# A change to a kernel

A Trainium2 kernel in Tile for eight cores. Each change is traced through the code before it is run; then its result is given, and at the end why.

## The inputs

From the reference program:

~~~python
kernel_name = 'mk_hybrid_d1_jaxref_r4_97bbbd'
~~~

The reference program's inputs, by name, type and shape, before any split over the cores:

~~~text
L0_attn_a_x: bfloat16 [4, 1024, 256]
L0_attn_a_w_qkv: bfloat16 [256, 768]
L0_attn_a_b_qkv: bfloat16 [768]
L0_attn_a_w_out: bfloat16 [256, 256]
L0_attn_a_b_out: bfloat16 [256]
L0_attn_b_log_dt: bfloat16 [256]
L0_attn_b_A_real_log: bfloat16 [256, 64]
L0_attn_b_A_imag: bfloat16 [256, 64]
L0_attn_b_C_real: bfloat16 [256, 64]
L0_attn_b_C_imag: bfloat16 [256, 64]
L0_attn_b_D: bfloat16 [256]
L0_attn_b_W_out: bfloat16 [256, 512]
L0_attn_b_b_out: bfloat16 [512]
L0_ffn_w_gate: bfloat16 [704, 256]
L0_ffn_w_up: bfloat16 [704, 256]
L0_ffn_w_down: bfloat16 [256, 704]
~~~

## The kernel

This version passes the check below.

~~~python
import math
import concourse.bass as bass
import concourse.tile as tile
from concourse import mybir
F32 = mybir.dt.float32
BF = mybir.dt.bfloat16
I16 = mybir.dt.int16
I32 = mybir.dt.int32
A = mybir.AluOpType
ACT = mybir.ActivationFunctionType
AX = mybir.AxisListType
GROUPS = [list(range(8))]
NEG = -1.0e30
TWO_PI = 6.2831845
def input_shard_spec():
    return {"L0_ffn_w_down": (("core_a", "core_b", "hbm"), None)}
class K:
    pass
def quant(nc, pool, src, P, nb, tag, eng, split=1):
    am = pool.tile([P, nb], F32, name=tag + "_am", tag=tag + "_am")
    nc.vector.tensor_reduce(am[:], src.rearrange("p j b -> p b j"), axis=AX.X, op=A.max, apply_absolute_value=True)
    yield
    sb = pool.tile([P, nb], BF, name=tag + "_sb", tag=tag + "_sb")
    nc.vector.tensor_scalar(sb[:], am[:], 1.0 / 6.0, 1e-12, A.mult, A.max)
    yield
    rb = pool.tile([P, nb], BF, name=tag + "_rb", tag=tag + "_rb")
    nc.vector.reciprocal(rb[:], sb[:])
    yield
    xn = pool.tile([P, 16, nb], BF, name=tag + "_xn", tag=tag + "_xn")
    eng[0].tensor_tensor(xn[:], src, rb[:].unsqueeze(1).to_broadcast([P, 16, nb]), A.mult)
    yield
    c = pool.tile([P, 16, nb], BF, name=tag + "_c", tag=tag + "_c")
    nc.vector.tensor_scalar(c[:].bitcast(I16), xn[:].bitcast(I16), 0x7F80, None, A.bitwise_and)
    yield
    nc.vector.tensor_scalar(c[:], c[:], 1.0, 96.0, A.max, A.mult)
    yield
    t = pool.tile([P, 16, nb], BF, name=tag + "_t", tag=tag + "_t")
    eng[1].tensor_tensor(t[:], xn[:], c[:], A.add)
    yield
    eng[2].tensor_tensor(xn[:], t[:], c[:], A.subtract)
    yield
    if split > 1:
        n = nb // split
        o = pool.tile([P, split, 16, n], BF, name=tag + "_o", tag=tag + "_o")
        eng[3].tensor_tensor(o[:].rearrange("p i j b -> p j i b"), xn[:].rearrange("p j (i b) -> p j i b", i=split), sb[:].rearrange("p (i b) -> p i b", i=split).unsqueeze(1).to_broadcast([P, 16, split, n]), A.mult)
        yield
        return o
    eng[3].tensor_tensor(t[:], xn[:], sb[:].unsqueeze(1).to_broadcast([P, 16, nb]), A.mult)
    yield
    return t
def rsqrt_dve(nc, pool, y, v, P, n, tag):
    nc.vector.tensor_scalar(y.bitcast(I32), v.bitcast(I32), -0.5, 1597463007.0, A.mult, A.add)
    t = pool.tile([P, n], F32, name=tag + "_nt", tag=tag + "_nt")
    for _ in range(3):
        nc.vector.tensor_tensor(t[:], y, y, A.mult)
        nc.vector.tensor_tensor(t[:], t[:], v, A.mult)
        nc.vector.tensor_scalar(t[:], t[:], -0.5, 1.5, A.mult, A.add)
        nc.vector.tensor_tensor(y, y, t[:], A.mult)
def weave(*gens):
    gens = list(gens)
    while gens:
        for g in list(gens):
            if next(g, g) is g:
                gens.remove(g)
            else:
                yield
def drain(g):
    while True:
        try:
            next(g)
        except StopIteration as e:
            return e.value
def moments(nc, k, pool, src, tag):
    st = pool.tile([128, 6], F32, name=tag + "_st", tag=tag + "_st")
    nc.vector.bn_stats(st[:], src)
    yield
    mv = pool.tile([128, 2], F32, name=tag + "_mv", tag=tag + "_mv", bufs=4)
    nc.vector.bn_aggr(mv[:], st[:])
    yield
    ve = pool.tile([128, 1], F32, name=tag + "_ve", tag=tag + "_ve")
    nc.vector.tensor_scalar(ve[:], mv[:, 1:2], 1e-5, None, A.add)
    yield
    rs = pool.tile([128, 1], F32, name=tag + "_rs", tag=tag + "_rs", bufs=4)
    nc.gpsimd.tensor_tensor(rs[:], ve[:], k.mhalf[:], A.pow)
    return mv, rs
def normalise(nc, pool, src, out, mv, rs, tag):
    nb = pool.tile([128, 1], F32, name=tag + "_nb", tag=tag + "_nb")
    nc.vector.scalar_tensor_tensor(nb[:], mv[:, 0:1], -1.0, rs[:], A.mult, A.mult)
    nc.scalar.activation(out, src, ACT.Identity, bias=nb[:], scale=rs[:])
class Ffn:
    def __init__(self, nc, k, wk, xs, tanh, add, tail):
        self.nc, self.k, self.wk, self.xs, self.tanh, self.add, self.tail = nc, k, wk, xs, tanh, add, tail
        self.mv, self.rs, self.xl, self.q, self.qT, self.h, self.hq, self.hqt, self.o, self.hT = ({} for _ in range(10))
    def ln1(self, c):
        if c > 3:
            return
        self.mv[c], self.rs[c] = yield from moments(self.nc, self.k, self.wk, self.xs[c], "ln")
    def ln2(self, c):
        if c > 3:
            return
        self.xl[c] = self.wk.tile([128, 16, 16], BF, name="xl", tag="xl")
        normalise(self.nc, self.wk, self.xs[c], self.xl[c][:].rearrange("p j b -> p b j"), self.mv.pop(c), self.rs.pop(c), "ln")
    def qx(self, c):
        if c > 3:
            return
        V = self.nc.vector
        self.q[c] = yield from quant(self.nc, self.wk, self.xl.pop(c)[:], 128, 16, "qx", (V, V, V, V))
    def b1(self, c):
        if c > 3:
            return
        nc, k, wk = self.nc, self.k, self.wk
        q = self.q.pop(c)
        trp = k.ps.tile([128, 2, 128], BF, name="trp", tag="tr")
        for kc in range(2):
            nc.tensor.transpose(trp[:, kc, :], q[:].rearrange("p j b -> p (j b)")[:, kc * 128:(kc + 1) * 128], k.ident[:])
        self.qT[c] = wk.tile([128, 2, 128], BF, name="qT", tag="qT")
        nc.scalar.copy(self.qT[c][:], trp[:])
    def b2(self, c, half, now=True):
        if c > 3:
            return lambda: None
        nc, k, wk = self.nc, self.k, self.wk
        G = nc.gpsimd
        qT = self.qT[c]
        if half == 0:
            self.h[c] = wk.tile([128, 16, 44], BF, name="h", tag="h")
        hf = self.h[c][:].rearrange("p j b -> p (j b)")
        sl = slice(half * 352, half * 352 + 352)
        g = k.ps.tile([128, 512], F32, name="g", tag="gu")
        u = k.ps.tile([128, 512], F32, name="u", tag="gu")
        for i, o in enumerate((g, u)):
            for kc in range(2):
                a0 = (kc * 2 + i) * 88
                nc.tensor.matmul(o[:, :352], qT[:, kc, :], k.wrec[:, half * 4:half * 4 + 4, a0:a0 + 88], start=kc == 0, stop=kc == 1)
        us = wk.tile([128, 352], BF, name="usb", tag="usb", bufs=4)
        if self.tanh:
            th = wk.tile([128, 352], F32, name="thf", tag="thf", bufs=2)
            nc.scalar.activation(th[:], g[:, :352], ACT.Tanh, scale=0.5)
            nc.scalar.activation(us[:], u[:, :352], ACT.Copy, scale=0.5)
        else:
            sg = wk.tile([128, 352], BF, name="sg", tag="gsb", bufs=2)
            nc.scalar.activation(sg[:], g[:, :352], ACT.Silu)
            nc.scalar.copy(us[:], u[:, :352])
        def mul():
            if self.tanh:
                o = wk.tile([128, 352], BF, name="sgf", tag="gsb", bufs=2)
                nc.vector.scalar_tensor_tensor(o[:], th[:], 1.0, g[:, :352], A.add, A.mult)
            else:
                o = sg
            G.tensor_tensor(hf[:, sl], o[:], us[:], A.mult)
        if now:
            mul()
        return mul
    def c(self, c):
        V, G = self.nc.vector, self.nc.gpsimd
        self.qT.pop(c)
        self.hqt[c] = yield from quant(self.nc, self.wk, self.h.pop(c)[:], 128, 44, "qh", (V, V, V, G if c < 3 else V))
    def d1(self, c):
        if c < 0:
            return
        nc, k, wk = self.nc, self.k, self.wk
        hqf = self.hqt.pop(c)[:].rearrange("p j b -> p (j b)")
        trh = k.ps.tile([128, 6, 128], BF, name="trh", tag="trh")
        for i in range(6):
            a = min(i * 128, 576)
            nc.tensor.transpose(trh[:, i, :], hqf[:, a:a + 128], k.ident[:])
        hT = wk.tile([128, 6, 128], BF, name="hT", tag="hT")
        nc.scalar.copy(hT[:], trh[:])
        self.hT[c] = hT
    def d2(self, c):
        if c < 0:
            return
        nc, k, wk = self.nc, self.k, self.wk
        hT = self.hT.pop(c)
        self.o[c] = o = k.ps.tile([128, 256], F32, name="o", tag="o")
        for i in range(6):
            nc.tensor.matmul(o[:], hT[:, i, :], k.drec[:, :, i * 32:i * 32 + 32], start=i == 0, stop=i == 5)
    def e1(self, c):
        if c >= 0:
            yield from self.add(c, self.o.pop(c))
    def e2(self, c):
        if c >= 0:
            self.tail(c)
    def loop(self):
        for c in range(4):
            self.ln2(c + 2)
            h, l, x = self.c(c), self.ln1(c + 3), self.qx(c + 2)
            for _ in range(4):
                next(h)
                next(l, None)
            drain(l)
            self.d1(c - 1)
            self.e2(c - 2)
            self.b2(c + 1, 0)
            self.d2(c - 1)
            mul = self.b2(c + 1, 1, False)
            for i in range(4):
                next(h)
                next(x, None)
                if i == 1 and self.tanh:
                    mul()
            drain(h)
            if not self.tanh:
                mul()
            drain(weave(self.e1(c - 1), x))
            self.b1(c + 2)
        sp = self.k.ps.tile([128, 512], F32, name="sp2", tag="gu")
        for _ in range(6):
            self.nc.tensor.matmul(sp[:], self.k.ident[:], self.k.wrec[:, 0:2, 0:256], start=True, stop=True, skip_group_check=True)
        self.d1(3)
        self.e2(2)
        self.d2(3)
        drain(self.e1(3))
        self.e2(3)
def s4_load(nc, k, ins, pw, pid):
    k.ld = pw.tile([32, 1], BF, name="ld")
    k.raw = pw.tile([32, 4, 64], BF, name="raw")
    k.drow = k.pk.tile([1, 32], BF, name="drow")
    q = nc.sync
    for kk in range(2):
        rows = bass.ds(pid * 16 + 128 * kk, 16)
        ps_ = slice(16 * kk, 16 * kk + 16)
        q.dma_start(k.ld[ps_, :], ins["L0_attn_b_log_dt"][rows].unsqueeze(1))
        q.dma_start(k.drow[:, ps_], ins["L0_attn_b_D"][rows].unsqueeze(0))
        for i, n in enumerate(("A_real_log", "A_imag", "C_real", "C_imag")):
            q.dma_start(k.raw[ps_, i, :], ins["L0_attn_b_" + n][rows, :])
def s4_prep_exp(nc, k, pw):
    k.dt = pw.tile([32, 1], F32, name="dt")
    nc.scalar.activation(k.dt[:], k.ld[:], ACT.Exp)
    k.ar = pw.tile([32, 64], F32, name="ar")
    nc.scalar.activation(k.ar[:], k.raw[:, 0, :], ACT.Exp)
def s4_prep(nc, k, pw):
    raw, dt, ar = k.raw, k.dt, k.ar
    D = nc.vector
    ai = pw.tile([32, 64], F32, name="ai")
    ex = pw.tile([32, 2, 64], F32, name="ex")
    k.mag = mag = pw.tile([32, 2, 64], F32, name="mag")
    k.ph = ph = pw.tile([32, 4, 64], F32, name="ph")
    tmp = pw.tile([32, 4, 64], F32, name="tmp")
    MG = 12582912.0
    k.inv = pw.tile([32, 64], F32, name="inv")
    sq = pw.tile([32, 64], F32, name="sq")
    D.tensor_copy(ai[:], raw[:, 1, :])
    D.tensor_scalar(ar[:], ar[:], -1.0, None, A.mult)
    D.tensor_scalar(ph[:, 0, :], ai[:], dt[:], 1.0 / (2 * math.pi), A.mult, A.mult)
    D.tensor_scalar(ex[:, 0, :], ar[:], dt[:], None, A.mult)
    D.tensor_scalar(tmp[:, 0, :], ph[:, 0, :], MG, -MG, A.add, A.add)
    D.tensor_scalar(ex[:, 1, :], ex[:, 0, :], 32.0, None, A.mult)
    D.tensor_tensor(ph[:, 0, :], ph[:, 0, :], tmp[:, 0, :], A.subtract)
    nc.scalar.activation(mag[:], ex[:], ACT.Exp)
    D.tensor_tensor(k.inv[:], ar[:], ar[:], A.mult)
    D.tensor_scalar(ph[:, 2, :], ph[:, 0, :], 32.0, None, A.mult)
    D.tensor_scalar(ph[:, 1, :], ph[:, 0, :], 0.25, None, A.add)
    D.tensor_tensor(sq[:], ai[:], ai[:], A.mult)
    D.tensor_scalar(ph[:, 3, :], ph[:, 2, :], 0.25, None, A.add)
    D.tensor_scalar(tmp[:, 1:3, :], ph[:, 1:3, :], MG, -MG, A.add, A.add)
    D.tensor_tensor(sq[:], sq[:], k.inv[:], A.add)
    D.tensor_scalar(tmp[:, 3, :], ph[:, 3, :], MG, -MG, A.add, A.add)
    D.tensor_tensor(ph[:, 1:4, :], ph[:, 1:4, :], tmp[:, 1:4, :], A.subtract)
    D.tensor_scalar(sq[:], sq[:], 0.5, None, A.mult)
    D.reciprocal(k.inv[:], sq[:])
    k.sn = pw.tile([32, 4, 64], F32, name="sn")
    k.sv = (ar, ai, mag, k.sn)
def s4_prep1(nc, k, pw):
    V = nc.gpsimd
    raw = k.raw
    ar, ai, mag, sn = k.sv
    S = pw.tile([32, 4, 128], F32, name="S")
    er = pw.tile([32, 2, 64], F32, name="er")
    V.tensor_tensor(er[:, 0, :], mag[:, 0, :], sn[:, 1, :], A.mult)
    V.tensor_tensor(er[:, 1, :], mag[:, 0, :], sn[:, 0, :], A.mult)
    em = pw.tile([32, 64], F32, name="em")
    V.tensor_scalar(em[:], er[:, 0, :], -1.0, None, A.add)
    T = [pw.tile([32, 64], F32, name=f"ct{i}") for i in range(6)]
    def cmul(o_r, o_i, xr, xi, yr, yi, conj):
        V.tensor_tensor(T[0][:], xr, yr, A.mult)
        V.tensor_tensor(T[1][:], xi, yi, A.mult)
        V.tensor_tensor(o_r, T[0][:], T[1][:], A.add if conj else A.subtract)
        V.tensor_tensor(T[0][:], xi, yr, A.mult)
        V.tensor_tensor(T[1][:], xr, yi, A.mult)
        V.tensor_tensor(o_i, T[0][:], T[1][:], A.subtract if conj else A.add)
    cmul(T[2][:], T[3][:], raw[:, 2, :], raw[:, 3, :], em[:], er[:, 1, :], False)
    cmul(T[4][:], T[5][:], T[2][:], T[3][:], ar[:], ai[:], True)
    V.tensor_tensor(S[:, 2, 64:128], T[4][:], k.inv[:], A.mult)
    V.tensor_tensor(S[:, 3, 64:128], T[5][:], k.inv[:], A.mult)
    V.tensor_copy(S[:, 0, 0:64], er[:, 0, :])
    V.tensor_scalar(S[:, 1, 0:64], er[:, 1, :], -1.0, None, A.mult)
    V.tensor_tensor(S[:, 0, 64:128], mag[:, 1, :], sn[:, 3, :], A.mult)
    V.tensor_tensor(S[:, 1, 64:128], mag[:, 1, :], sn[:, 2, :], A.mult)
    V.memset(S[:, 2, 0:64], 1.0)
    V.memset(S[:, 3, 0:64], 0.0)
    k.S = S
def s4_prep2(nc, k, pw, ps):
    D, V, S, drow = nc.vector, nc.gpsimd, k.S, k.drow
    tp = ps.tile([128, 4, 32], F32, name="tp", tag="o")
    for i in range(4):
        nc.tensor.transpose(tp[:, i, :], S[:, i, :], k.identf[:])
    w = pw.tile([128, 2, 32], F32, name="w")
    D.tensor_copy(w[:], tp[:, 0:2, :])
    yield
    TR = pw.tile([128, 32, 32], F32, name="TR")
    TI = pw.tile([128, 32, 32], F32, name="TI")
    D.tensor_copy(TR[:, 31, :], tp[:, 2, :])
    yield
    D.tensor_copy(TI[:, 31, :], tp[:, 3, :])
    yield
    t1 = [pw.tile([128, 16, 32], F32, name=f"t1{i}") for i in range(2)]
    t2 = [pw.tile([128, 16, 32], F32, name=f"t2{i}") for i in range(2)]
    TB = k.pk.tile([128, 2, 32, 32], BF, name="TB")
    ws = [w]
    for s in range(4):
        cur = ws[s]
        nw = pw.tile([128, 2, 32], F32, name=f"w{s}")
        a = pw.tile([128, 2, 32], F32, name=f"wa{s}")
        D.tensor_tensor(a[:], cur[:], cur[:], A.mult)
        yield
        D.scalar_tensor_tensor(nw[:, 1, :], cur[:, 0, :], 2.0, cur[:, 1, :], A.mult, A.mult)
        yield
        D.tensor_tensor(nw[:, 0, :], a[:, 0, :], a[:, 1, :], A.subtract)
        yield
        ws.append(nw)
    for s in range(5):
        if s == 3:
            yield
        if s == 4:
            D.tensor_copy(TB[:, 0, 16:], TR[:, 16:, :])
            yield
        m = 1 << s
        wr = ws[s][:, 0, :].unsqueeze(1).to_broadcast([128, m, 32])
        wi = ws[s][:, 1, :].unsqueeze(1).to_broadcast([128, m, 32])
        src, dst = slice(32 - m, 32), slice(32 - 2 * m, 32 - m)
        for i, (T, a1, a2, op) in enumerate(((TR, wr, wi, A.subtract), (TI, wi, wr, A.add))):
            e = D if s >= 3 and i == 0 else V
            e.tensor_tensor(t1[i][:, :m, :], TR[:, src, :], a1, A.mult)
            if e is D:
                yield
            e.tensor_tensor(t2[i][:, :m, :], TI[:, src, :], a2, A.mult)
            if e is D:
                yield
            e.tensor_tensor(T[:, dst, :] if s < 4 else TB[:, i, 0:16, :], t1[i][:, :m, :], t2[i][:, :m, :], op)
            if e is D:
                yield
    D.tensor_copy(TB[:, 1, 16:], TI[:, 16:, :])
    yield
    k.PB = k.pk.tile([128, 32, 32], BF, name="PB")
    k.QB = k.pk.tile([128, 32, 32], BF, name="QB")
    for i in range(2):
        nc.sync.dma_start(k.QB[i * 64:i * 64 + 64], TB[0:64, i])
        nc.sync.dma_start(k.PB[i * 64:i * 64 + 64], TB[64:128, i])
def s4_constants(nc, k, pw):
    D, kd, drow = nc.gpsimd, k.kd, k.drow
    zz = pw.tile([32, 128], BF, name="zz")
    D.memset(zz[:], 0.0)
    nc.sync.dma_start(kd[:, 1024:1152], zz[:])
    dz = pw.tile([1, 32, 32], BF, name="dz")
    D.memset(dz[:], 0.0)
    D.tensor_copy(dz[:, :, 31], drow[:])
    e31 = pw.tile([1, 32], BF, name="e31")
    D.memset(e31[:], 0.0)
    D.memset(e31[:, 31:32], 1.0)
    k.dz, k.e31 = dz, e31
def s4_kernel(nc, k, pw, ps):
    D = nc.vector
    PB, QB = k.PB, k.QB
    kd = k.kd
    dz, e31 = k.dz, k.e31
    ksb = pw.tile([32, 32, 32], BF, name="ksb")
    for hh in range(2):
        kp = ps.tile([32, 16, 32], F32, name="kp", tag="o")
        hs = slice(hh * 16, hh * 16 + 16)
        for j in range(16):
            h = hh * 16 + j
            nc.tensor.matmul(kp[:, j, :], PB[:, :, h], QB[:, :, h], start=j == 0, stop=False, skip_group_check=True)
        nc.tensor.matmul(kp[:], e31[:], dz[:, hs, :], start=False, stop=True, skip_group_check=True)
        nc.scalar.copy(ksb[:, hs, :], kp[:])
        nc.sync.dma_start(kd[hs, 0:1024].rearrange("h (a b) -> a h b", a=32), ksb[:, hs, :])
    base = kd[:, :]
    for q in range(8):
        src = bass.AP(base.tensor, base.offset + q * 4 * 1152, [[1, 128], [1152, 4], [1, 1024]])
        nc.sync.dma_start(k.G[:, q * 4:q * 4 + 4, :], src)
def ffn_weights(nc, k, pw, wgu, wd):
    D, g = nc.vector, nc.gpsimd
    wp = pw.tile([88, 16, 32], BF, name="wp")
    D.tensor_copy(wp[:].rearrange("p j (i b) -> p i j b", i=2), wgu[:].rearrange("p i (b j) -> p i j b", j=16))
    yield
    k.qw = yield from quant(nc, pw, wp[:], 88, 32, "qw", (D, D, D, D), split=2)
def ffn_weights_d(nc, k, pw, wgu, wd):
    D, g = nc.vector, nc.gpsimd
    wdp = pw.tile([32, 16, 44], BF, name="wdp")
    D.tensor_copy(wdp[:], wd[:].rearrange("p (b j) -> p j b", j=16))
    yield
    k.qd = yield from quant(nc, pw, wdp[:], 32, 44, "qd", (D, D, D, D))
    k.dsend = pw.tile([128, 6, 32], BF, name="dsend")
    g.memset(k.dsend[:], 0.0)
    yield
def ffn_weights_send(nc, tc, k, pw, ps):
    wsend, dsend = pw.tile([128, 2, 2, 88], BF, name="wsend"), k.dsend
    tp = ps.tile([128, 4, 128], BF, name="wtp", tag="tr")
    for i in range(2):
        for kc in range(2):
            nc.tensor.transpose(tp[:, kc * 2 + i, :88], k.qw[:, i].rearrange("p j b -> p (j b)")[:, kc * 128:kc * 128 + 128], k.ident[:88, :88])
    nc.scalar.copy(wsend[:].rearrange("p a b c -> p (a b) c"), tp[:, :, :88])
    qf = k.qd[:].rearrange("p j b -> p (j b)")
    tp = ps.tile([128, 6, 32], BF, name="dtp", tag="o")
    for i in range(6):
        a = min(i * 128, 576)
        nc.tensor.transpose(tp[:, i, :], qf[:, a:a + 128], k.ident[:32, :32])
    nc.scalar.copy(dsend[:, 0:5, :], tp[:, 0:5, :])
    nc.scalar.copy(dsend[64:, 5, :], tp[64:, 5, :])
    wrec, drec = k.wrec, k.drec
    cm = tc.collective(replica_groups=GROUPS, shared_outs=[wrec[:], drec[:]], sems=2)
    cc = cm.__enter__()
    cc.remote_dma_broadcast_einops(wrec[:], wsend[:].rearrange("p a b c -> p (a b c)"), remote_sem=cc.sems[0], repeat="R p f -> S p R f")
    cc.remote_dma_broadcast_einops(drec[:], dsend[:].rearrange("p a b -> p (a b)"), remote_sem=cc.sems[1], repeat="R p f -> S p R f")
    def arrive():
        cc.wait_inc(cc.sems[0], 16, acquire=[wrec[:]])
        cc.wait_inc(cc.sems[1], 16, acquire=[drec[:]])
        cm.__exit__(None, None, None)
    return arrive
def attention_front(nc, k, at, ps, xb, xh, w, prep):
    D, g = nc.vector, nc.gpsimd
    ident = k.ident
    mv = at.tile([128, 5, 2], F32, name="l1mv")
    D.memset(mv[:, 4, :], 1.0)
    for c in range(5):
        P = 128 if c < 4 else 64
        st = at.tile([128, 6], F32, name="l1st", tag="l1st", bufs=5)
        D.bn_stats(st[:P, :], xb[:, c, :] if c < 4 else xh[:])
        D.bn_aggr(mv[:P, c, :], st[:P, :])
    ve = at.tile([128, 5], F32, name="l1ve")
    rs = at.tile([128, 5], F32, name="l1rs")
    D.tensor_scalar(ve[:], mv[:, :, 1], 1e-5, None, A.add)
    g.tensor_tensor(rs[:], ve[:], k.mhalf[:].to_broadcast([128, 5]), A.pow)
    xnT = at.tile([128, 2, 576], BF, name="xnT")
    s4_prep_exp(nc, k, k.pw)
    for c in range(5):
        P = 128 if c < 4 else 64
        xn = at.tile([128, 256], BF, name="xn", tag="xn", bufs=5)
        D.tensor_scalar(xn[:P, :], xb[:, c, :] if c < 4 else xh[:], mv[:P, c, 0:1], rs[:P, c:c + 1], A.subtract, A.mult)
        tp = ps.tile([128, 2, 128], BF, name="xtp", tag="big")
        for kc in range(2):
            nc.tensor.transpose(tp[:, kc, :P], xn[:P, kc * 128:kc * 128 + 128], ident[:P, :P])
        if c < 4:
            nc.scalar.copy(xnT[:, :, 32 + c * 128:160 + c * 128], tp[:])
        else:
            nc.scalar.copy(xnT[:, :, 0:32], tp[:, :, 0:32])
            nc.scalar.copy(xnT[:, :, 544:576], tp[:, :, 32:64])
    s4_prep(nc, k, k.pw)
    k.spin(2)
    QT = at.tile([128, 2, 512], BF, name="QT")
    KT = at.tile([128, 2, 576], BF, name="KT")
    k.KT, k.xnT, k.QT = KT, xnT, QT
    for gi in range(2):
        qp = ps.tile([128, 512], F32, name="qp", tag="big")
        for kc in range(2):
            nc.tensor.matmul(qp[:], w.qkv[:, kc, gi * 128:gi * 128 + 128], xnT[:, kc, 32:544], start=kc == 0, stop=kc == 1)
        nc.scalar.activation(QT[:, gi, :], qp[:], ACT.Identity, bias=w.bqk[:, gi:gi + 1])
        for hf in range(2):
            kp = ps.tile([128, 512], F32, name="kp2", tag="big")
            for kc in range(2):
                nc.tensor.matmul(kp[:, :288], w.qkv[:, kc, 256 + gi * 128:384 + gi * 128], xnT[:, kc, hf * 288:hf * 288 + 288], start=kc == 0, stop=kc == 1)
            D.tensor_scalar(KT[:, gi, hf * 288:hf * 288 + 288], kp[:, :288], w.bqk[:, 2 + gi:3 + gi], None, A.add)
        k.spin(4)
        drain(query_blocks(nc, k, gi, 0))
    nc.scalar.activation(k.sn[:], k.ph[:], ACT.Sin, scale=TWO_PI)
    nc.scalar.activation(k.junk[:], k.ident[0:1, 0:1], ACT.Exp)
def query_blocks(nc, k, gi, half):
    b = slice(half * 8, half * 8 + 8)
    src = k.QT[:, gi, half * 256:half * 256 + 256].rearrange("p (b q) -> p b q", q=32)
    for h in range(8):
        o = k.Qbd[:, gi, b, h, :]
        if h >= 6:
            nc.scalar.activation(o, src, ACT.Copy, scale=k.hsel[:, h:h + 1])
        else:
            nc.vector.tensor_scalar(o, src, k.hsel[:, h:h + 1], None, A.mult)
            yield
class Attention:
    def __init__(self, nc, k, at, ps, xb, w):
        self.nc, self.k, self.at, self.ps, self.xb, self.w = nc, k, at, ps, xb, w
        self.nm, self.ov, self.pt, self.on, self.oT = {}, {}, {}, {}, {}
    def value(self, b):
        nc, k, w = self.nc, self.k, self.w
        vp = self.ps.tile([128, 256], F32, name="vp", tag="big")
        for kc in range(2):
            nc.tensor.matmul(vp[:], k.xnT[:, kc, b * 64:b * 64 + 128], w.qkv[:, kc, 512:768], start=kc == 0, stop=kc == 1)
        nc.scalar.copy(k.Vt[b][:, :, 0:16], vp[:].rearrange("p (h d) -> p h d", d=16))
    def bias(self):
        nc, w = self.nc, self.w
        bp = self.ps.tile([1, 256], F32, name="bp", tag="o")
        for kc in range(2):
            nc.tensor.matmul(bp[:], w.bv[:, kc:kc + 1], w.wo[:, kc, :], start=kc == 0, stop=kc == 1)
        nc.vector.tensor_tensor(w.bo[:], w.bo[:], bp[:], A.add)
    def peak(self, c, bb):
        if c > 3:
            return
        nc, k, Qbd, KT = self.nc, self.k, self.k.Qbd, self.k.KT
        if bb == 0:
            self.nm[c] = self.at.tile([128, 16], BF, name="nm", tag="nm", bufs=2)
        sp = self.ps.tile([128, 512], F32, name="sp", tag="big")
        t0 = c * 128 + bb * 32
        for j in range(4):
            gi, hh = j // 2, j % 2
            nc.tensor.matmul(sp[:, j * 96:j * 96 + 96], Qbd[:, gi, c * 4 + bb, hh * 4:hh * 4 + 4, :].rearrange("p h q -> p (h q)"), KT[:, gi, t0:t0 + 96], start=j == 0, stop=False, skip_group_check=True)
        edge = k.eF if (c, bb) == (0, 0) else (k.eL if (c, bb) == (3, 3) else None)
        if edge is not None:
            nc.tensor.matmul(sp[:, :384], k.ones1, edge[:].unsqueeze(1).to_broadcast([1, 4, 96]), start=False, stop=False, skip_group_check=True)
        nc.tensor.matmul(sp[:, :384], k.ident[:], k.mk[:].unsqueeze(1).to_broadcast([128, 4, 96]), start=False, stop=True, skip_group_check=True)
        nc.vector.tensor_reduce(self.nm[c][:, bb * 4:bb * 4 + 4], sp[:, :384].rearrange("p (h k) -> p h k", h=4), axis=AX.X, op=A.max, negate=True)
    def turn(self, c):
        if c > 3:
            return
        nc, k = self.nc, self.k
        tpm = self.ps.tile([128, 128], BF, name="tpm", tag="tr")
        nc.tensor.transpose(tpm[32:48, :], self.nm.pop(c)[:], k.ident[:])
        nc.scalar.copy(k.RM[c % 2][32:48, :], tpm[32:48, :])
    def scores(self, c, i):
        nc, k, Qbd, KT, rm = self.nc, self.k, self.k.Qbd, self.k.KT, self.k.RM[c % 2]
        bb, gi = i // 2, i % 2
        b = 2 * c + bb
        st = self.ps.tile([128, 512], F32, name="st", tag="big")
        for _ in range(1 if c < 3 else 2):
            nc.tensor.matmul(st[:], KT[:, gi, b * 64:b * 64 + 128], Qbd[:, gi, 2 * b:2 * b + 2].rearrange("p b h q -> p (b h q)"), start=True, stop=False, skip_group_check=True)
        edge = k.kF if b == 0 else (k.kL if b == 7 else None)
        if edge is not None:
            nc.tensor.matmul(st[:], edge[:], k.ones512[:], start=False, stop=False, skip_group_check=True)
        for j in range(4):
            qb, hh = j // 2, j % 2
            r = (2 * bb + qb) * 4 + gi * 2 + hh
            nc.tensor.matmul(st[:, j * 128:j * 128 + 128], k.EM[:, r, :], rm[:], start=False, stop=j == 3, skip_group_check=True)
        pt = self.at.tile([128, 8, 2, 32], BF, name="pt", tag="pt", bufs=4)
        nc.scalar.activation(pt[:].rearrange("p h b q -> p b h q"), st[:].rearrange("p (b h q) -> p b h q", b=2, h=8), ACT.Exp, scale=0.25)
        self.pt[c, i] = pt
    def mix(self, c, i):
        nc, k = self.nc, self.k
        if i == 0:
            self.ov[c] = self.ps.tile([128, 16, 17], F32, name="ov", tag="ov")
        bb, gi = i // 2, i % 2
        pt = self.pt.pop((c, i))
        for h in range(8):
            nc.tensor.matmul(self.ov[c][bb * 64:bb * 64 + 64, gi * 8 + h, :], pt[:, h].rearrange("p b q -> p (b q)"), k.Vt[2 * c + bb][:, gi * 8 + h, :], start=True, stop=True, skip_group_check=True)
    def norm(self, c):
        nc = self.nc
        ov = self.ov.pop(c)
        rc = self.at.tile([128, 16], F32, name="rc", tag="rc", bufs=2)
        nc.vector.reciprocal(rc[:], ov[:, :, 16])
        self.on[c] = self.at.tile([128, 16, 16], BF, name="on", tag="on", bufs=2)
        nc.vector.tensor_tensor(self.on[c][:], ov[:, :, 0:16], rc[:].unsqueeze(2).to_broadcast([128, 16, 16]), A.mult)
    def out1(self, c):
        if c < 0:
            return
        nc, k = self.nc, self.k
        on = self.on.pop(c)
        tp = self.ps.tile([128, 2, 128], BF, name="otp", tag="tr")
        for kc in range(2):
            nc.tensor.transpose(tp[:, kc, :], on[:].rearrange("p h d -> p (h d)")[:, kc * 128:kc * 128 + 128], k.ident[:])
        self.oT[c] = self.at.tile([128, 2, 128], BF, name="oT", tag="oT", bufs=2)
        nc.scalar.copy(self.oT[c][:], tp[:])
    def out2(self, c):
        if c < 0:
            return
        nc, k, w = self.nc, self.k, self.w
        oT = self.oT.pop(c)
        op = self.ps.tile([128, 256], F32, name="op", tag="o")
        for kc in range(2):
            nc.tensor.matmul(op[:], oT[:, kc, :], w.wo[:, kc, :], start=kc == 0, stop=False)
        nc.tensor.matmul(op[:], k.ones1, w.bo[:], start=False, stop=True)
        nc.vector.tensor_tensor(k.x[:, c, :], op[:], self.xb[:, c, :], A.add)
    def chunk(self, c, slot):
        self.scores(c, 0)
        self.scores(c, 1)
        self.out1(c - 1)
        self.peak(c + 1, 0)
        slot(0)
        self.mix(c, 0)
        self.peak(c + 1, 1)
        if c < 3:
            self.out2(c - 1)
        slot(1)
        self.scores(c, 2)
        if c == 3:
            self.out2(c - 1)
        self.mix(c, 1)
        self.peak(c + 1, 2)
        slot(2)
        self.scores(c, 3)
        self.peak(c + 1, 3)
        slot(3)
        self.mix(c, 2)
        if c < 3:
            self.value(2 * c + 2)
        self.turn(c + 1)
        if c < 3:
            self.value(2 * c + 3)
        self.mix(c, 3)
        self.norm(c)
        slot(4)
def kernel(tc, ins, outs):
    nc = tc.nc
    k = K()
    k.tc = tc
    out = outs[0].rearrange("b l d -> (b l) d")
    xf = ins["L0_attn_a_x"].rearrange("b l d -> (b l) d")
    k.kd = nc.dram_tensor("kd", [32, 1152], BF)
    pid = nc.sync.partition_id()
    vpid = nc.gpsimd.partition_id()
    g = nc.gpsimd
    with (
        tc.tile_pool(name="cp", bufs=1) as cp,
        tc.tile_pool(name="at", bufs=1) as at,
        tc.tile_pool(name="pk", bufs=1) as pk,
        nc.allow_low_precision("bf16 kernel"),
        nc.allow_non_contiguous_dma(reason="small tables"),
    ):
        BUFS = {"big": 4, "tr": 1, "ov": 2, "o": 1}
        BUFS2 = {"gu": 4, "tr": 1, "trh": 1, "o": 2}
        class Banks:
            def __init__(self, pool, bufs):
                self.pool, self.bufs = pool, bufs
            def tile(self, shape, dt, name, tag):
                return self.pool.tile(shape, dt, name=name, tag=tag, bufs=self.bufs[tag])
        psa_cm = tc.tile_pool(name="psa", bufs=1, space=bass.MemoryType.PSUM)
        ps = Banks(psa_cm.__enter__(), BUFS)
        k.ps = ps
        w = K()
        pw_cm = tc.tile_pool(name="pw", bufs=1)
        pw = pw_cm.__enter__()
        k.pk = pk
        xb = cp.tile([128, 4, 256], BF, name="xb")
        xv = xf[bass.ds(pid * 512, 512), :].rearrange("(c p) d -> p c d", p=128)
        nc.sync.dma_start(xb[:], xv)
        xh = at.tile([64, 256], BF, name="xh")
        nc.sync.dma_start(xh[0:32, :], xf[bass.ds(((pid + 7) % 8) * 512 + 480, 32), :])
        nc.sync.dma_start(xh[32:64, :], xf[bass.ds(((pid + 1) % 8) * 512, 32), :])
        w.qkv = at.tile([128, 2, 768], BF, name="wqkv")
        nc.scalar.dma_start(w.qkv[:], ins["L0_attn_a_w_qkv"].rearrange("(k p) n -> p k n", p=128))
        w.bqk = at.tile([128, 4], BF, name="bqk")
        nc.scalar.dma_start(w.bqk[:], ins["L0_attn_a_b_qkv"][0:512].rearrange("(c p) -> p c", p=128))
        w.bv = at.tile([128, 2], BF, name="bv")
        nc.scalar.dma_start(w.bv[:], ins["L0_attn_a_b_qkv"][512:768].rearrange("(c p) -> p c", p=128))
        s4_load(nc, k, ins, pw, pid)
        wgu = pw.tile([88, 2, 256], BF, name="wgu")
        for i, n in enumerate(("L0_ffn_w_gate", "L0_ffn_w_up")):
            wv = ins[n].rearrange("(b j) k -> j b k", j=16)
            for jj in range(2):
                nc.sync.dma_start(wgu[jj * 44:jj * 44 + 44, i, :], wv[bass.ds(pid * 2 + jj, 1), :, :].rearrange("o b k -> (o b) k"))
        wd = pw.tile([32, 704], BF, name="wd")
        nc.sync.dma_start(wd[:], ins["L0_ffn_w_down"][:, :])
        w.wo = at.tile([128, 2, 256], BF, name="wo")
        nc.scalar.dma_start(w.wo[:], ins["L0_attn_a_w_out"].rearrange("(k p) n -> p k n", p=128))
        w.bo = at.tile([1, 256], BF, name="bo")
        nc.scalar.dma_start(w.bo[:], ins["L0_attn_a_b_out"][:].unsqueeze(0))
        ws4 = cp.tile([128, 2, 512], BF, name="ws4")
        nc.scalar.dma_start(ws4[:], ins["L0_attn_b_W_out"].rearrange("(k p) n -> p k n", p=128))
        b4 = cp.tile([1, 512], BF, name="b4")
        nc.scalar.dma_start(b4[:], ins["L0_attn_b_b_out"][:].unsqueeze(0))
        k.Qbd = at.tile([128, 2, 16, 8, 32], BF, name="Qbd", tag="Qbd")
        k.hsel = at.tile([128, 8], F32, name="hsel")
        g.memset(k.hsel[:], 1.0)
        g.affine_select(out=k.hsel[:], in_=k.hsel[:], compare_op=A.is_ge, fill=0.0, base=0, pattern=[[-16, 8]], channel_multiplier=1)
        g.affine_select(out=k.hsel[:], in_=k.hsel[:], compare_op=A.is_ge, fill=0.0, base=15, pattern=[[16, 8]], channel_multiplier=-1)
        k.junk = cp.tile([1, 1], F32, name="junk")
        k.mhalf = cp.tile([128, 1], F32, name="mhalf")
        g.memset(k.mhalf[:], -0.5)
        k.ident = cp.tile([128, 128], BF, name="ident")
        g.memset(k.ident[:], 0.0)
        g.affine_select(out=k.ident[:], in_=k.ident[:], compare_op=A.not_equal, fill=1.0, base=0, pattern=[[-1, 128]], channel_multiplier=1)
        k.ones512 = cp.tile([1, 512], BF, name="ones512")
        g.memset(k.ones512[:], 1.0)
        k.ones1 = k.ones512[:, 0:128].unsqueeze(2).rearrange("p a b -> p (a b)")
        k.Vt = [at.tile([128, 16, 17], BF, name=f"V{i}") for i in range(8)]
        for t_ in k.Vt:
            g.memset(t_[:, :, 16:17], 1.0)
        par = vpid % 2
        def masks():
            k.mk = at.tile([128, 96], BF, name="mk")
            g.memset(k.mk[:], 0.0)
            for p0 in range(0, 128, 32):
                v = k.mk[p0:p0 + 32, :]
                g.affine_select(out=v, in_=v, compare_op=A.is_ge, fill=NEG, base=0, pattern=[[1, 96]], channel_multiplier=-1)
                g.affine_select(out=v, in_=v, compare_op=A.is_ge, fill=NEG, base=64, pattern=[[-1, 96]], channel_multiplier=1)
            e2 = at.tile([1, 2, 2, 96], BF, name="e2")
            g.memset(e2[:], 0.0)
            g.memset(e2[:, 0, 0, 0:32], NEG)
            g.memset(e2[:, 1, 1, 64:96], NEG)
            k.eF = at.tile([1, 96], BF, name="eF")
            k.eL = at.tile([1, 96], BF, name="eL")
            g.tensor_copy(k.eF[:], e2[:, 0, bass.ds(par, 1), :].rearrange("p o f -> p (o f)"))
            g.tensor_copy(k.eL[:], e2[:, 1, bass.ds(par, 1), :].rearrange("p o f -> p (o f)"))
            g.tensor_copy(k.kF[:, 0:32], k.eF[:, 0:32])
            g.tensor_copy(k.kL[:, 96:128], k.eL[:, 64:96])
            m32 = at.tile([32, 2, 128], BF, name="m32")
            g.memset(m32[:], 0.0)
            for i in range(2):
                g.affine_select(out=m32[:, i], in_=m32[:, i], compare_op=A.is_ge, fill=NEG, base=-32 * i, pattern=[[1, 128]], channel_multiplier=-1)
                g.affine_select(out=m32[:, i], in_=m32[:, i], compare_op=A.is_ge, fill=NEG, base=64 + 32 * i, pattern=[[-1, 128]], channel_multiplier=1)
            g.memset(k.EM[32:64].bitcast(F32), 0.0)
            g.tensor_copy(k.EM[32:48], k.ident[32:48, 32:48].unsqueeze(2).to_broadcast([16, 16, 128]))
            k.m32 = m32
        def masks_late():
            for t_ in k.RM:
                nc.vector.tensor_copy(t_[0:32, :].rearrange("p (h q) -> p h q", h=4), k.ident[0:32, 0:32].unsqueeze(1).to_broadcast([32, 4, 32]))
            for i in range(2):
                nc.vector.tensor_copy(k.EM[0:32, i * 8:i * 8 + 8].rearrange("p (b g) k -> p b g k", b=2), k.m32[:].unsqueeze(2).to_broadcast([32, 2, 4, 128]))
        k.identf = cp.tile([32, 32], F32, name="identf")
        g.tensor_copy(k.identf[:], k.ident[:32, :32])
        flip = cp.tile([128, 128], BF, name="flip")
        g.memset(flip[:], 0.0)
        g.affine_select(out=flip[:], in_=flip[:], compare_op=A.not_equal, fill=1.0, base=-127, pattern=[[1, 128]], channel_multiplier=1)
        k.x = cp.tile([128, 4, 256], F32, name="x")
        x = [k.x[:, c, :] for c in range(4)]
        k.wrec = cp.tile([128, 8, 4 * 88], BF, name="wrec")
        k.drec = cp.tile([128, 8, 192], BF, name="drec")
        warm = at.tile([128, 512], BF, name="warm")
        k.pw = pw
        k.kF = at.tile([1, 128], BF, name="kF")
        k.kL = at.tile([1, 128], BF, name="kL")
        k.EM = at.tile([128, 16, 128], BF, name="EM")
        k.RM = [at.tile([128, 128], BF, name=f"RM{i}") for i in range(2)]
        e_ = mybir.EngineType
        manual = tc.manual_schedule(engines={e_.PE, e_.Activation, e_.DVE})
        manual.__enter__()
        nc.vector.memset(warm[:].bitcast(F32), 0.0)
        nc.vector.memset(k.kF[:], 0.0)
        nc.vector.memset(k.kL[:], 0.0)
        for t_ in k.RM:
            nc.vector.memset(t_[:].bitcast(F32), 0.0)
        nc.vector.memset(k.EM[64:128].bitcast(F32), 0.0)
        wps = ps.tile([128, 512], F32, name="wps", tag="o")
        def spin(n):
            for i in range(n):
                nc.tensor.matmul(wps[:], warm[:, 0:128], warm[:], start=True, stop=True, skip_group_check=True)
        k.spin = spin
        spin(25)
        attention_front(nc, k, at, ps, xb, xh, w, None)
        masks()
        inner = tc.manual_schedule(engines={e_.Pool})
        inner.__enter__()
        t = Attention(nc, k, at, ps, xb, w)
        masks_late()
        for bb in range(4):
            t.peak(0, bb)
            spin(1)
        t.value(0)
        spin(5)
        t.turn(0)
        t.value(1)
        t.bias()
        s4_prep1(nc, k, pw)
        s4_constants(nc, k, pk)
        qb = weave(query_blocks(nc, k, 0, 1), query_blocks(nc, k, 1, 1))
        p2 = s4_prep2(nc, k, pw, ps)
        pf = weave(ffn_weights(nc, k, pw, wgu, wd), ffn_weights_d(nc, k, pw, wgu, wd))
        def take(g, n):
            for _ in range(n):
                if next(g, g) is g:
                    break
        def slot0(i):
            take(qb, (4, 4, 0, 4, 0)[i])
            if i == 3:
                drain(qb)
                take(pf, 3)
            if i == 4:
                take(p2, 6)
                take(pf, 5)
        t.chunk(0, slot0)
        def slot1(i):
            take(pf, (2, 2, 0, 3, 4)[i])
        t.chunk(1, slot1)
        m0, q0 = {}, {}
        def early(c):
            m0[c] = yield from moments(nc, k, at, x[c], f"m{c}")
        def early_norm(c):
            m0[c] = (at.tile([128, 16, 16], BF, name=f"xl{c}"), *m0[c])
            normalise(nc, at, x[c], m0[c][0][:].rearrange("p j b -> p b j"), m0[c][1], m0[c][2], f"m{c}")
        def early_quant(c):
            V = nc.vector
            q0[c] = yield from quant(nc, at, m0[c][0][:], 128, 16, f"q{c}", (V, V, V, V))
        def slot2(i):
            if i == 0:
                drain(pf)
            elif i == 1:
                take(p2, 10)
            elif i == 3:
                k.arrive = ffn_weights_send(nc, tc, k, pw, ps)
                drain(weave(early(0), early(1)))
            elif i == 4:
                take(p2, 3)
        t.chunk(2, slot2)
        pools = []
        def swap():
            pw_cm.__exit__(None, None, None)
            for n, b in (("gp", 1), ("wk", 2)):
                cm = tc.tile_pool(name=n, bufs=b, reuse_waits="tile")
                pools.append(cm)
                setattr(k, n, cm.__enter__())
        def slot3(i):
            if i == 0:
                early_norm(0)
                early_norm(1)
            elif i == 1:
                drain(early_quant(0))
            elif i == 2:
                drain(p2)
            elif i == 4:
                drain(early_quant(1))
                k.arrive()
        t.chunk(3, slot3)
        swap()
        gp, wk = k.gp, k.wk
        if gp is not None:
            k.G = gp.tile([128, 32, 1024], BF, name="G")
            us = cp.tile([128, 8, 4, 32], BF, name="us")
            m3 = {}
            def add1(c, o):
                nc.vector.tensor_tensor(x[c], o[:], x[c], A.add)
                yield
                m3[c] = yield from moments(nc, k, wk, x[c].rearrange("p (k s i) -> p s k i", k=2, s=8), "ln3")
            def tail1(c):
                normalise(nc, wk, x[c].rearrange("p (k s i) -> p s k i", k=2, s=8), us[:, :, c, :].rearrange("p s (k i) -> p s k i", k=2), *m3.pop(c), "ln3")
            f = Ffn(nc, k, wk, x, False, add1, tail1)
            f.q = q0
            f.b1(0)
            psa_cm.__exit__(None, None, None)
            psb_cm = tc.tile_pool(name="psb", bufs=1, space=bass.MemoryType.PSUM, reuse_waits="tile")
            k.ps = ps = t.ps = Banks(psb_cm.__enter__(), BUFS2)
            f.b2(0, 0)
            t.out1(3)
            f.b2(0, 1)
            t.out2(3)
            drain(f.ln1(2))
            f.b1(1)
            s4_kernel(nc, k, pk, ps)
            f.loop()
            zps = [ps.tile([128, 512], F32, name="zp", tag="gu") for c in range(4)]
            for c in range(4):
                nc.tensor.matmul(zps[c][:], k.ones1, b4[:], start=True, stop=False, skip_group_check=True)
            ur = cp.tile([128, 8, 128], BF, name="ur")
            with tc.collective(replica_groups=GROUPS, shared_outs=[ur[:]], sems=1) as cc:
                cc.remote_dma_broadcast_einops(ur[:], us[:].rearrange("p s c h -> p s (c h)"), remote_sem=cc.sems[0], rearrange="R p S f -> S p R f")
                cc.wait_inc(cc.sems[0], 16, acquire=[ur[:]])
            uv = ur[:].rearrange("p (b w) (c h) -> p b (w c) h", w=2, c=4)
            yrs = []
            ys = [cp.tile([128, 8, 4, 16], BF, name=f"ys{i}") for i in range(2)]
            yrs = [cp.tile([128, 8, 64], BF, name=f"yr{i}") for i in range(2)]
            for hh in range(2):
                yp = ps.tile([128, 16, 4, 8], F32, name="yp", tag="o")
                for j in range(16):
                    h = hh * 16 + j
                    for d in range(8):
                        nc.tensor.matmul(yp[:, j, :, d:8], k.G[:, h, 896 - d * 128:1024 - d * 128], uv[:, :, 0:8 - d, h], start=d == 0, stop=d == 7, skip_group_check=True)
                nc.scalar.activation(ys[hh][:].rearrange("p (b w) c h -> p h b (w c)", w=2), yp[:], ACT.Gelu_apprx_tanh)
                with tc.collective(replica_groups=GROUPS, shared_outs=[yrs[hh][:]], sems=1) as cc:
                    cc.remote_dma_broadcast_einops(yrs[hh][:], ys[hh][:].rearrange("p s c h -> p s (c h)"), remote_sem=cc.sems[0], rearrange="R p S f -> S p R f")
                    cc.wait_inc(cc.sems[0], 16, acquire=[yrs[hh][:]])
            yc = [cp.tile([128, 4, 8, 16], BF, name=f"yc{i}") for i in range(2)]
            yT = cp.tile([128, 2, 4, 128], BF, name="yT")
            busy = ps.tile([128, 512], F32, name="sp3", tag="o")
            for hh in range(2):
                nc.vector.tensor_copy(yc[hh][:], yrs[hh][:].rearrange("p s (c h) -> p c s h", c=4))
                tp = ps.tile([128, 4, 128], BF, name="ytp", tag="tr" if hh else "trh")
                for c in range(4):
                    nc.tensor.transpose(tp[:, c], yc[hh][:, c].rearrange("p s h -> p (s h)"), flip[:])
                nc.scalar.copy(yT[:, hh, 0:2], tp[:, 0:2])
                nc.scalar.copy(yT[:, hh, 2:4], tp[:, 2:4])
                for c in range(4):
                    nc.tensor.matmul(zps[c][:], yT[:, hh, c], ws4[:, hh, :], start=False, stop=hh == 1, skip_group_check=True)
            ths = []
            for c in range(4):
                th = wk.tile([128, 256], F32, name="th", tag="th", bufs=4)
                nc.scalar.activation(th[:], zps[c][:, 256:512], ACT.Tanh, scale=0.5)
                ths.append(th)
            def glu(c):
                zp, th = zps[c], ths[c]
                t1 = wk.tile([128, 256], F32, name="t1g", tag="t1g")
                nc.vector.scalar_tensor_tensor(t1[:], th[:], 1.0, zp[:, 0:256], A.add, A.mult)
                yield
                nc.vector.scalar_tensor_tensor(x[c], t1[:], 0.5, x[c], A.mult, A.add)
                yield
            fs = cp.tile([128, 4, 256], BF, name="fs")
            ev = at.tile([128, 4, 8, 256], BF, name="ev", tag="Qbd")
            every = [ev[:, i] for i in range(4)]
            with tc.collective(replica_groups=GROUPS, shared_outs=every, sems=4) as cc:
                def arrive(c):
                    if c >= 0:
                        cc.wait_inc(cc.sems[c], 16, acquire=[every[c]])
                        nc.sync.dma_start(out[:, :].rearrange("(r c p) d -> c p r d", c=4, p=128)[c], every[c])
                def add2(c, o):
                    nc.vector.tensor_tensor(fs[:, c, :], o[:], x[c], A.add)
                    yield
                    cc.remote_dma_broadcast_einops(every[c], fs[:, c, :], remote_sem=cc.sems[c], repeat="R p f -> S p R f")
                def tail2(c):
                    arrive(c - 1)
                f = Ffn(nc, k, wk, x, True, add2, tail2)
                drain(glu(0))
                drain(weave(f.ln1(0), glu(1)))
                f.ln2(0)
                drain(weave(f.ln1(1), glu(2)))
                drain(weave(f.qx(0), glu(3)))
                f.b1(0)
                f.ln2(1)
                f.b2(0, 0)
                drain(weave(f.qx(1), f.ln1(2)))
                f.b2(0, 1)
                f.b1(1)
                f.loop()
                arrive(3)
            inner.__exit__(None, None, None)
            manual.__exit__(None, None, None)
            psb_cm.__exit__(None, None, None)
            for cm in reversed(pools):
                cm.__exit__(None, None, None)
~~~

## The check

Each version is built for the chip and then run in the instruction-level simulator with its race detector on. The run must end, and the outputs must be finite and agree with the reference within bounds. A version can fail by a data race, a semaphore race, a deadlock, NaN or inf, wrong values, a read of memory that it has not written, or a refusal by the build. The simulator fills memory that was never written with NaN and refuses most reads of bytes that still belong to an earlier tile. Tile gives a tile its slot at its first write; tiles of one tag take their slots in the order in which the code first writes them, while other ready work may be reordered; a deadlock over slots is found when the kernel is built.

## Change 1, to the kernel above

~~~diff
--- before.py
+++ after.py
@@ -247,19 +247,21 @@
     D.tensor_scalar(ex[:, 1, :], ex[:, 0, :], 32.0, None, A.mult)
     D.tensor_tensor(ph[:, 0, :], ph[:, 0, :], tmp[:, 0, :], A.subtract)
     nc.scalar.activation(mag[:], ex[:], ACT.Exp)
-    D.tensor_tensor(k.inv[:], ar[:], ar[:], A.mult)
     D.tensor_scalar(ph[:, 2, :], ph[:, 0, :], 32.0, None, A.mult)
     D.tensor_scalar(ph[:, 1, :], ph[:, 0, :], 0.25, None, A.add)
-    D.tensor_tensor(sq[:], ai[:], ai[:], A.mult)
     D.tensor_scalar(ph[:, 3, :], ph[:, 2, :], 0.25, None, A.add)
     D.tensor_scalar(tmp[:, 1:3, :], ph[:, 1:3, :], MG, -MG, A.add, A.add)
-    D.tensor_tensor(sq[:], sq[:], k.inv[:], A.add)
     D.tensor_scalar(tmp[:, 3, :], ph[:, 3, :], MG, -MG, A.add, A.add)
     D.tensor_tensor(ph[:, 1:4, :], ph[:, 1:4, :], tmp[:, 1:4, :], A.subtract)
-    D.tensor_scalar(sq[:], sq[:], 0.5, None, A.mult)
-    D.reciprocal(k.inv[:], sq[:])
     k.sn = pw.tile([32, 4, 64], F32, name="sn")
     k.sv = (ar, ai, mag, k.sn)
+    def late():
+        D.tensor_tensor(k.inv[:], ar[:], ar[:], A.mult)
+        D.tensor_tensor(sq[:], ai[:], ai[:], A.mult)
+        D.tensor_tensor(sq[:], sq[:], k.inv[:], A.add)
+        D.tensor_scalar(sq[:], sq[:], 0.5, None, A.mult)
+        D.reciprocal(k.inv[:], sq[:])
+    k.late = late
 def s4_prep1(nc, k, pw):
     V = nc.gpsimd
     raw = k.raw
@@ -458,9 +460,13 @@
             kp = ps.tile([128, 512], F32, name="kp2", tag="big")
             for kc in range(2):
                 nc.tensor.matmul(kp[:, :288], w.qkv[:, kc, 256 + gi * 128:384 + gi * 128], xnT[:, kc, hf * 288:hf * 288 + 288], start=kc == 0, stop=kc == 1)
-            D.tensor_scalar(KT[:, gi, hf * 288:hf * 288 + 288], kp[:, :288], w.bqk[:, 2 + gi:3 + gi], None, A.add)
-        k.spin(4)
+            o = KT[:, gi, hf * 288:hf * 288 + 288]
+            if gi == 0:
+                D.tensor_scalar(o, kp[:, :288], w.bqk[:, 2 + gi:3 + gi], None, A.add)
+            else:
+                nc.scalar.activation(o, kp[:, :288], ACT.Identity, bias=w.bqk[:, 2 + gi:3 + gi])
         drain(query_blocks(nc, k, gi, 0))
+    k.spin(2)
     nc.scalar.activation(k.sn[:], k.ph[:], ACT.Sin, scale=TWO_PI)
     nc.scalar.activation(k.junk[:], k.ident[0:1, 0:1], ACT.Exp)
 def query_blocks(nc, k, gi, half):
@@ -694,12 +700,11 @@
                 g.affine_select(out=m32[:, i], in_=m32[:, i], compare_op=A.is_ge, fill=NEG, base=64 + 32 * i, pattern=[[-1, 128]], channel_multiplier=1)
             g.memset(k.EM[32:64].bitcast(F32), 0.0)
             g.tensor_copy(k.EM[32:48], k.ident[32:48, 32:48].unsqueeze(2).to_broadcast([16, 16, 128]))
-            k.m32 = m32
+            for i in range(2):
+                g.tensor_copy(k.EM[0:32, i * 8:i * 8 + 8].rearrange("p (b g) k -> p b g k", b=2), m32[:].unsqueeze(2).to_broadcast([32, 2, 4, 128]))
         def masks_late():
             for t_ in k.RM:
                 nc.vector.tensor_copy(t_[0:32, :].rearrange("p (h q) -> p h q", h=4), k.ident[0:32, 0:32].unsqueeze(1).to_broadcast([32, 4, 32]))
-            for i in range(2):
-                nc.vector.tensor_copy(k.EM[0:32, i * 8:i * 8 + 8].rearrange("p (b g) k -> p b g k", b=2), k.m32[:].unsqueeze(2).to_broadcast([32, 2, 4, 128]))
         k.identf = cp.tile([32, 32], F32, name="identf")
         g.tensor_copy(k.identf[:], k.ident[:32, :32])
         flip = cp.tile([128, 128], BF, name="flip")
@@ -736,11 +741,11 @@
         inner.__enter__()
         t = Attention(nc, k, at, ps, xb, w)
         masks_late()
+        k.late()
         for bb in range(4):
             t.peak(0, bb)
-            spin(1)
         t.value(0)
-        spin(5)
+        spin(2)
         t.turn(0)
         t.value(1)
         t.bias()
@@ -851,14 +856,12 @@
                 with tc.collective(replica_groups=GROUPS, shared_outs=[yrs[hh][:]], sems=1) as cc:
                     cc.remote_dma_broadcast_einops(yrs[hh][:], ys[hh][:].rearrange("p s c h -> p s (c h)"), remote_sem=cc.sems[0], rearrange="R p S f -> S p R f")
                     cc.wait_inc(cc.sems[0], 16, acquire=[yrs[hh][:]])
-            yc = [cp.tile([128, 4, 8, 16], BF, name=f"yc{i}") for i in range(2)]
             yT = cp.tile([128, 2, 4, 128], BF, name="yT")
             busy = ps.tile([128, 512], F32, name="sp3", tag="o")
             for hh in range(2):
-                nc.vector.tensor_copy(yc[hh][:], yrs[hh][:].rearrange("p s (c h) -> p c s h", c=4))
                 tp = ps.tile([128, 4, 128], BF, name="ytp", tag="tr" if hh else "trh")
                 for c in range(4):
-                    nc.tensor.transpose(tp[:, c], yc[hh][:, c].rearrange("p s h -> p (s h)"), flip[:])
+                    nc.tensor.transpose(tp[:, c], yrs[hh][:].rearrange("p s (c h) -> p c s h", c=4)[:, c], flip[:])
                 nc.scalar.copy(yT[:, hh, 0:2], tp[:, 0:2])
                 nc.scalar.copy(yT[:, hh, 2:4], tp[:, 2:4])
                 for c in range(4):
~~~

### Trace

1. The hunks in order.
   - `s4_prep`: five vector ops on `k.inv` and `sq` move into a closure `late`, stored as `k.late`.
   - `attention_front`: for `gi == 1` the KT bias add moves from vector to a scalar `activation` with Identity. `k.spin(4)` per `gi` goes, and one `k.spin(2)` follows the loop.
   - `masks`: two copies from `m32` into `k.EM[0:32]` move from vector (in `masks_late`) to gpsimd; `k.m32` goes.
   - Main body: `k.late()` is called after `masks_late()`; `spin(1)` per `bb` goes and `spin(5)` becomes `spin(2)`.
   - Tail: `yc` tiles and their copy go; the transposes read a strided view of `yrs[hh]`.

2. `late` order. Question: does any reader of `k.inv` come before its write?
   - Outside `late`, `k.inv` is read only in `s4_prep1`, as in `V.tensor_tensor(S[:, 2, 64:128], T[4][:], k.inv[:], A.mult)`.
   - Program order is `masks_late()`, `k.late()`, the four `peak` calls, `value(0)`, `turn(0)`, `value(1)`, `bias()`, `s4_prep1`. The five writes are traced before the read, so Tile records a read-after-write edge and emits the wait.
   - `ar` was negated in place by `D.tensor_scalar(ar[:], ar[:], -1.0, None, A.mult)`, still in `s4_prep`, so `late` squares the negated value as before. `ai` is not rewritten.

3. Slots of `k.inv` and `sq`. The pool `pw` has `bufs=1`, and these tiles take default tags from their names.
   - Their first write now falls after `k.sn` is first written by the Sin activation. No other `pw` tile has the name `inv` or `sq`, so no slot is shared.
   - `pw` closes in `swap()`, after chunk 3, well after `late`. The closure captures `D`, `ar`, `ai`, `sq` and `k`, all defined.
   - The `sq` order is `ai*ai`, plus `inv`, times 0.5, then reciprocal into `k.inv`: the same arithmetic.

4. KT on the scalar engine. Question: are the operands legal?
   - `o = KT[:, gi, hf*288:...]` is bf16 SBUF `[128, 288]`; `kp[:, :288]` is fp32 PSUM; the bias `w.bqk[:, 2 + gi:3 + gi]` is `[128, 1]` bf16.
   - The same function already issues `nc.scalar.activation(QT[:, gi, :], qp[:], ACT.Identity, bias=w.bqk[:, gi:gi + 1])` with the same dtypes.
   - With `gi = 1` the bias column is `3:4`, inside `[128, 4]`. The value is `kp + bias`, as before.
   - Identity stands in the Exp/Sin region already; a table change, if any, alters time only.

5. Variable `o` in `attention_front` shadows nothing: `query_blocks` has its own `o`.

6. PSUM tag `big` with 4 slots. Allocation order in the loop is `qp, kp2, kp2` per `gi`, unchanged. The reader of the `gi = 1` `kp2` tiles is now Activation; slot release depends on the reader, and Tile emits that wait. Manual schedule covers PE, Activation and DVE, so their program order stands.
   - Could order deadlock? On Activation: QT(1), KT(1, 0), KT(1, 1), then `query_blocks` copies, then Sin. Each waits only on work of earlier program position. On PE, a later `big` tile (`sp` in `peak`) waits for earlier readers. All edges run forward in program order, so no cycle forms.

7. `spin` and `wps`. `wps` is tagged `o`, `bufs` 1 in `BUFS`. Its last access must precede the next `o` tile's first write.
   - Before, the last spin was `spin(5)`; now it is `spin(2)` at the same place, before `turn(0)`. The next `o` tile is `bp` in `bias()`, later. The PE writes of `wps` stay before `bp`, in order.
   - Spin results are never read, so counts alter time only.

8. EM on gpsimd. Question: do other writes to `k.EM[0:32]` or its readers conflict?
   - Other EM writes: vector memset of `[64:128]`, gpsimd memset of `[32:64]` and gpsimd copy to `[32:48]`. `[0:32]` is written only by the two new copies, `i = 0` rows 0..7 and `i = 1` rows 8..15, so all 16 rows are covered.
   - Readers are `k.EM[:, r, :]` in `scores`, first at `t.chunk(0, slot0)`, traced later; the wait follows.
   - Operand shape: the destination is `[32, 8, 128]` split as `p (b g) k`, `b = 2`, giving `[32, 2, 4, 128]`; the source `m32[:]` `[32, 2, 128]` unsqueezed at 2 gives `[32, 2, 1, 128]`, broadcast to `[32, 2, 4, 128]`. These are the old vector operands. Both lie in SBUF, so the PSUM ban on GpSimd does not bite.
   - The Trainium skill's GPSIMD page warns that a Pool instruction reading partitions which a different core wrote in the preceding one can read stale bytes. Here `m32` is read and written on partitions 0..31, each core on its own 16, so lanes match.
   - `m32` is bf16 filled by memset and four `affine_select` ops, two per `i`, all traced before the copies.

9. Pool order. `masks()` runs inside `manual` but before `inner`, so Pool work there may be reordered by readiness while keeping data edges. `k.EM` slot is assigned at its first write, and EM has its own tag. The vector memset of `k.EM[64:128]` is traced first in manual DVE order. No slot is contended.

10. The name `m32` in `masks_late`: the old body read `k.m32`; the new one does not. No other line names `k.m32`.

11. Tail transposes. `yrs[hh]` is `[128, 8, 64]`; the view `p s (c h) -> p c s h` with `c = 4` gives `[128, 4, 8, 16]`, and `[:, c]` gives `[128, 8, 16]`, strides 64 and 1.
   - Passing code gave a merged `[128, 128]`; here 8×16 cannot merge, since the step over `s` is 64 while 16 elements run. So `transpose` receives a 3-D input operand.
   - Question: does the builder accept it? `out = in.T @ identity`: the data `in_` has K = 128 partitions and 128 free elements, while `tp[:, c]` is `[128, 128]`. The matmul calls already pass multi-dim operands, such as `k.wrec[:, half * 4:half * 4 + 4, a0:a0 + 88]` as moving and `KT`/`Qbd` views, but a 3-D stationary operand or a shape check on transpose is not shown. `PB[:, :, h]` is a strided 2-D stationary operand.
   - If the check compares `out.shape` with `in_.shape` reversed, a 3-D input fails; if it counts free elements, it passes. The Trainium skill does not say. The SBUF page gives engine operands up to a 4-D pattern, so the hardware form holds `[128][8][16]`.
   - Values: element `(s, h)` at `s*64 + c*16 + h` becomes output row `s*16 + h`, as `yc` gave. Partition bound is kept.

12. Ordering of that read. `cc.wait_inc(cc.sems[0], 16, acquire=[yrs[hh][:]])` acquires `yrs[hh]`; the new reader is PE in place of DVE. The acquire is a tracked write of the tile, so the PE read takes an edge from it. Nothing rewrites `yrs` later.
   - `flip` is bf16 and `yrs` bf16, and `tp` is bf16: dtypes match for transposes.

13. Space: two `yc` tiles of 1 KiB per partition leave `cp`; nothing grows.

14. Weighing. Steps 2 to 10 leave no fault. The riskiest new access is the PE read of the strided `yrs[hh]` view, closed for data by `cc.wait_inc(..., acquire=[yrs[hh][:]])`, while the builder's acceptance of its 3-D shape rests on an unseen check. The forecast is a pass, with a build refusal the chief alternative.

Verdict before the run: it passes the check (chance of passing: 79 in 100).

### Result

The version was refused by the build.

~~~text
AssertionError: matmul: the stationary operand (lhsT) lowers to [[512, 128], [64, 8], [1, 16]], which must be a [K, M] pattern with exactly one free dimension (got 3 dims including the partition dim); slice or rearrange lhsT so its free dims merge (the compiler back end: "RHS AP can only have one free dimension")
~~~

## Trying a fix

Step 11 left the builder's rule open; the message settles it. A transpose takes its data as the stationary operand, which may have only one free dimension. The changed line reads `[:, c]` of `yrs[hh]` as `p c s h`: partition row 512, `s` at step 64 for 8, `h` at step 1 for 16. A merge needs 64 to equal 16 times 1. The removed `yc` copy made that step 16. A repair has to supply one step over `(s h)` without the copy. If each 64-element block is stored as `(h c)`, `h` steps by 4, 16 times 4 is 64, and the view becomes step 4, count 128. So the order changes where `ys` is written, and the broadcast carries it unchanged. The other transposes read merged views.

~~~diff
--- before.py
+++ after.py
@@ -845,5 +845,5 @@
             uv = ur[:].rearrange("p (b w) (c h) -> p b (w c) h", w=2, c=4)
             yrs = []
-            ys = [cp.tile([128, 8, 4, 16], BF, name=f"ys{i}") for i in range(2)]
+            ys = [cp.tile([128, 8, 16, 4], BF, name=f"ys{i}") for i in range(2)]
             yrs = [cp.tile([128, 8, 64], BF, name=f"yr{i}") for i in range(2)]
             for hh in range(2):
@@ -853,7 +853,7 @@
                     for d in range(8):
                         nc.tensor.matmul(yp[:, j, :, d:8], k.G[:, h, 896 - d * 128:1024 - d * 128], uv[:, :, 0:8 - d, h], start=d == 0, stop=d == 7, skip_group_check=True)
-                nc.scalar.activation(ys[hh][:].rearrange("p (b w) c h -> p h b (w c)", w=2), yp[:], ACT.Gelu_apprx_tanh)
+                nc.scalar.activation(ys[hh][:].rearrange("p s h c -> p h s c"), yp[:].rearrange("p h b (w c) -> p h (b w) c", w=2), ACT.Gelu_apprx_tanh)
                 with tc.collective(replica_groups=GROUPS, shared_outs=[yrs[hh][:]], sems=1) as cc:
-                    cc.remote_dma_broadcast_einops(yrs[hh][:], ys[hh][:].rearrange("p s c h -> p s (c h)"), remote_sem=cc.sems[0], rearrange="R p S f -> S p R f")
+                    cc.remote_dma_broadcast_einops(yrs[hh][:], ys[hh][:].rearrange("p s h c -> p s (h c)"), remote_sem=cc.sems[0], rearrange="R p S f -> S p R f")
                     cc.wait_inc(cc.sems[0], 16, acquire=[yrs[hh][:]])
             yT = cp.tile([128, 2, 4, 128], BF, name="yT")
@@ -862,5 +862,5 @@
                 tp = ps.tile([128, 4, 128], BF, name="ytp", tag="tr" if hh else "trh")
                 for c in range(4):
-                    nc.tensor.transpose(tp[:, c], yrs[hh][:].rearrange("p s (c h) -> p c s h", c=4)[:, c], flip[:])
+                    nc.tensor.transpose(tp[:, c], yrs[hh][:].rearrange("p s (h c) -> p c (s h)", c=4)[:, c], flip[:])
                 nc.scalar.copy(yT[:, hh, 0:2], tp[:, 0:2])
                 nc.scalar.copy(yT[:, hh, 2:4], tp[:, 2:4])
~~~

The stationary view lowers to a single free dimension of step 4 and count 128, like the strided `PB[:, :, h]`. Its row order `s * 16 + h` still matches `ws4`. Both Gelu operands are `[128, 16, 8, 4]`, and `ys` keeps its size, so the broadcast and its count of 16 stand. The new risks are the split-and-merge `rearrange` calls, whose strides work out, and a fault hidden elsewhere in the change by the early refusal. Chance of passing: 88 in 100.

The patched version passed the check.

The pass confirms that a stationary view with one free dimension of step 4 is accepted and that the `(h c)` order keeps values right; the patched version was not run on a chip. The patch cures the fault, adds no ordering and gives up no part of the change. "The other transposes read merged views" is inexact: `S[:, i, :]` is a plain slice, also with one free dimension.

## Why change 1 failed

The rule comes from the build's message: a stationary operand must be a `[K, M]` pattern with exactly one free dimension, and a transpose's data is that operand. Before the change, `nc.vector.tensor_copy(yc[hh][:], ...)` protected the line: it reordered the data so that `rearrange("p s h -> p (s h)")` could merge the dimensions of `yc[hh][:, c]`.

On a chip. The build refuses this version, so no program exists and nothing reaches a chip.

The trace in hindsight. Step 11 reached the place and worked out that "8×16 cannot merge". It then treated the multi-dimensional moving operand `k.wrec[:, half * 4:half * 4 + 4, a0:a0 + 88]` as support, and leaned on the general 4-D operand form, which does not show that a stationary operand may have two free dimensions. The `KT`/`Qbd` example there is false: every matmul use of these, stationary or moving, has one free dimension, either a plain slice of `KT` or `Qbd` merged by `rearrange("p h q -> p (h q)")` or `rearrange("p b h q -> p (b h q)")`.

The passing kernel gave the hint. Each transpose or matmul in it passes a stationary operand with one free dimension, often flattened explicitly, as in `on[:].rearrange("p h d -> p (h d)")`. Step 14 named this shape check as the open risk, yet forecast a pass.

The copy was not the only way to such an operand. The patched version writes `ys` with `c` innermost, so the received block already merges over `s` and `h`.

Step 12 holds: `wait_inc` makes this core's later accesses of `yrs[hh]` wait for the count.

To carry over. When a change gives a transpose or matmul a new stationary operand, for example by dropping a copy that reorders the data, work out the steps of that operand and check that its free dimensions merge into one; a moving operand with several free dimensions is no evidence for it.
